# A change to a kernel

A Trainium2 kernel in raw Bass. Each change is traced through the code before it is run; then its result is given, and at the end why.

## The inputs

The reference program's inputs, by name, type and shape:

~~~text
x: float32 [4, 256, 128]
ctx_1024: float32 [4, 1601, 128]
mask_Bx1xSxS2_ff0: float32 [4, 1, 256, 1601]
L0_xattn_Wq: float32 [128, 128]
L0_xattn_bq: float32 [128]
L0_xattn_Wk: float32 [128, 128]
L0_xattn_bk: float32 [128]
L0_xattn_Wv: float32 [128, 128]
L0_xattn_bv: float32 [128]
L0_xattn_Wo: float32 [128, 128]
L0_xattn_bo: float32 [128]
L0_ffn_Wp: float32 [128, 128]
L0_ffn_sim_matrix: float32 [8, 128]
L0_ffn_temperature: float32 []
L0_ffn_W1: float32 [8, 128, 512]
L0_ffn_b1: float32 [8, 512]
L0_ffn_W2: float32 [8, 512, 128]
L0_ffn_b2: float32 [8, 128]
~~~

## The kernel

This version passes the check below. Parts that the changes do not touch are left out, as marked.

~~~python
from contextlib import ExitStack
import concourse.bass as bass
from concourse import mybir
ALU = mybir.AluOpType
ACT = mybir.ActivationFunctionType
AX_X = mybir.AxisListType.X
F32 = mybir.dt.float32
BF16 = mybir.dt.bfloat16
U32 = mybir.dt.uint32
P = 128
LN_EPS = 1e-5
L2_EPS = 1e-12
MASK_SCALE = -1e9
PARTS = 3
TERMS = [(0, 0), (0, 1), (0, 2), (1, 0), (1, 1), (2, 0)]
LAG = 2
def layer(nc, x, ctx_kv, mask, Wq, bq, Wk, bk, Wv, bv, Wo, bo, Wp, sim, temp, W1, b1, W2, b2, out):
    B, S, D = x.shape
    KV = ctx_kv.shape[1]
    E, _, F = W1.shape
    H = 16
    HD = D // H
    HG = 4
    PAIRS = H // 2
    PR = 2 * HD
    CROW = len(TERMS) * PR
    KROWS = CROW + PARTS
    NCH = -(-KV // P)
    KEYS = [min(P, KV - c * P) for c in range(NCH)]
    SLOTS = HG * NCH
    TT = S // P
    NT = B * TT
    FC = F // P
    EF = E * FC
    GW = D + E
    INV_SQRT_D = float(D) ** -0.5
    BANK = 512
# ... lines 38 to 57 stand in the diff
    BURST = [20, 36]
    DOWN = [21, 37]
    steps = list(before)
    at_slot = {}
    for b in range(B):
        for slot, kind, rel, part in during:
            if 0 <= b + rel < B and (kind, b + rel, part) not in before:
                at_slot[b, slot] = (len(steps), kind, b + rel, part)
                steps.append((kind, b + rel, part))
# ... lines 67 to 72 stand in the diff
        def psum(name, shape):
            return ctx.enter_context(nc.psum_tensor(name, shape, F32))
        def sem(name):
            return ctx.enter_context(nc.semaphore(name))
        xs = sb("xs", [P, NT, D])
        ctx_nat = sb("ctx_nat", [P, NCH, D])
        mask_nat = sb("mask_nat", [P, MB, TT, 2 * P])
        maskT = sb("maskT", [P, NCH, S])
# ... lines 81 to 87 stand in the diff
        probs = sb("probs", [P, 2, 4 * S])
# ... lines 89 to 95 stand in the diff
        b2_rows = sb("b2_rows", [E, D])
        sim_rows = sb("sim_rows", [E, D])
        simT = sb("simT", [P, E])
# ... lines 99 to 105 stand in the diff
        minus_half = sb("minus_half", [P, NT])
        iota8 = sb("iota8", [P, E])
        stats = sb("stats", [P, NT, 6])
        moments = sb("moments", [P, NT, 2])
# ... lines 110 to 122 stand in the diff
        gsc = sb("gsc", [P, TT, E])
        sumsq = sb("sumsq", [P, TT])
        rnorm = sb("rnorm", [P, TT])
        junk = sb("junk", [P, D])
# ... lines 127 to 135 left out
        combT = sb("combT", [E, S])
        hid = sb("hid", [P, HALF * FC, S])
        flat = hid[:, :, :].rearrange("p a s -> p (a s)")
        xn1 = flat[:, 0:NT * D]
        xn1T = flat[:, NT * D:NT * D + B * S]
# ... lines 141 to 146 left out
        score = [psum(f"score{i}", [P, 4 * S]) for i in range(2)]
# ... lines 148 to 156 stand in the diff
        out_done = sem("out_done")
        consts = sem("consts")
        pool_step = sem("pool_step")
# ... lines 160 to 166 stand in the diff
        pv_done = sem("pv_done")
        pv_taken = sem("pv_taken")
# ... lines 169 to 184 stand in the diff
        rnorm_ready = sem("rnorm_ready")
# ... lines 186 to 190 left out
        down_taken = sem("down_taken")
# ... lines 192 to 198 stand in the diff
        @block.sync
        def _(sp):
# ... lines 201 to 212 stand in the diff
                    k0, k1 = 2 * i * P, min(2 * (i + 1) * P, KV)
                    sp.dma_start(mask_nat[:, n % MB, :, 0:k1 - k0],
                                 mask[b, 0].rearrange("(t p) k -> p t k", p=P)[:, :, k0:k1]).then_inc(mask_in[n % MB], 16)
            def stack_keys(b, hg):
                sp.wait_ge(ksplit_done, b + 1)
                if b > 0:
                    sp.wait_ge(scored, (b - 1) * SLOTS + (hg + 1) * NCH)
                for pair in (2 * hg, 2 * hg + 1):
                    for t, (kp, _) in enumerate(TERMS):
                        sp.dma_start(kstack[t * PR:(t + 1) * PR, pair, :],
                                     kpart[kp][pair * PR:(pair + 1) * PR, :]).then_inc(ks_in[hg], 16)
            def place_shift(b):
                sp.wait_ge(shift_ready, b + 1)
# ... lines 226 to 255 stand in the diff
                    sp.dma_start(w2[:, :, :], W2.rearrange("e (c p) d -> p (e c) d", p=P)).then_inc(w2_in, 16)
                    load_ctx(1)
                if b + 1 < B:
                    stack_keys(b + 1, 0)
                    stack_keys(b + 1, 1)
                    if b + 2 < B:
# ... lines 262 to 268 stand in the diff
                    sp.dma_start(out[b - 1].rearrange("(t p) d -> p t d", p=P),
                                 xs[:, (b - 1) * TT:b * TT, :]).then_inc(out_done, 16)
            sp.wait_ge(result_ready, B)
            sp.dma_start(out[B - 1].rearrange("(t p) d -> p t d", p=P), xs[:, (B - 1) * TT:, :]).then_inc(out_done, 16)
            sp.wait_ge(out_done, 16 * B)
        @block.gpsimd
        def _(pool):
            chain = [0]
            def link(ins):
                chain[0] += 1
                ins.then_inc(pool_step, 1)
                pool.wait_ge(pool_step, chain[0])
            link(nc.gpsimd.memset(ident[:, :], 0.0))
# ... lines 282 to 303 stand in the diff
                pool.wait_ge(kstat_done, b + 1)
                link(nc.gpsimd.tensor_tensor(kT[:, :], kT[:, :], kpart[0][:, :], ALU.subtract))
# ... lines 306 to 313 stand in the diff
                        pool.dma_start(qstack[t * PR:(t + 1) * PR, :, pair],
                                       qhalf[qp][pair * PR:(pair + 1) * PR]).then_inc(qs_in[hg], 16)
            pool.wait_ge(sq_pool, 1)
            nc.gpsimd.tensor_tensor(tiny[0:E, 3:4], tiny[0:E, 2:3], minus_half[0:E, 0:1],
                                    ALU.pow).then_inc(rsim_ready, 1)
# ... lines 319 to 330 left out
        def _(pe):
            ffn_uses = [0]
            ffn_owner = []
            def ffn_bank():
                n = ffn_uses[0]
                ffn_uses[0] += 1
                if n >= 2:
                    who, count = ffn_owner[n - 2]
# ... lines 339 to 357 stand in the diff
                    pe.wait_ge(ctx_in, 32 * (b + 1))
                    for j, c in enumerate(range(4 * i, min(4 * i + 4, NCH))):
# ... lines 360 to 370 stand in the diff
                                                start=True, stop=True)
                elif kind == "maskT":
                    n4 = b * NM2 + i
                    pe.wait_ge(mask_in[n4 % MB], 16 * (n4 // MB + 1))
                    for j, c in enumerate(range(2 * i, min(2 * i + 2, NCH))):
                        k = KEYS[c]
                        for t in range(TT):
                            at = j * S + t * P
                            last = nc.tensor.transpose(misc[0:k, at:at + P], mask_nat[:, n4 % MB, t, j * P:j * P + k],
# ... lines 380 to 409 stand in the diff
                elif kind == "combT":
                    pe.wait_ge(comb_ready, b + 1)
# ... lines 412 to 417 stand in the diff
                last.then_inc(misc_full, 1)
            def scores(b, hg, ch):
                g = b * SLOTS + hg * NCH + ch
                if ch == 0:
                    pe.wait_ge(ks_in[hg], 16 * 2 * len(TERMS) * (b + 1))
# ... lines 423 to 458 left out
            def down(b, h, u):
# ... lines 460 to 465 left out
                for c in range(FC):
                    last = nc.tensor.matmul(bank[:, 0:D], hid[:, e * FC + c, t * P:(t + 1) * P],
                                            w2[:, (h * HALF + e) * FC + c, :], start=(c == 0), stop=(c == FC - 1))
                last.then_inc(ffn_full, 1)
# ... lines 470 to 476 stand in the diff
                    scores(b, slot // NCH, slot % NCH)
# ... lines 478 to 495 left out
            for u in range(DOWNS):
                down(B - 1, 1, u)
# ... lines 498 to 512 stand in the diff
                        nc.scalar.activation(junk[:, :], misc[:, t * GW:t * GW + D], ACT.Square,
                                             accum_out=sumsq[:, t:t + 1]).then_inc(sq_done, 1)
                        act.wait_ge(sq_done, b * TT + t + 1)
# ... lines 516 to 524 left out
            def gelus(b, h):
                if b > 0 or h > 0:
                    act.wait_ge(ffn_full, (2 * b + h) * (UPS + DOWNS))
                for n in range(UPS):
                    use = (2 * b + h) * (UPS + DOWNS) + n
                    act.wait_ge(ffn_full, use + 1)
                    for j in range(2):
                        i = 2 * n + j
                        k = h * HALF * FC + i
# ... lines 534 to 539 stand in the diff
                for slot in range(SLOTS):
# ... lines 541 to 543 left out
                    if b > 0 and slot == 14:
# ... lines 545 to 551 stand in the diff
        @block.vector
        def _(dve):
            chain = [0]
            def link(ins):
                chain[0] += 1
                ins.then_inc(dve_step, 1)
                dve.wait_ge(dve_step, chain[0])
# ... lines 559 to 607 stand in the diff
                    w = c1 - c0
                    bvv = bv_all[0:k, :].rearrange("p (h d) -> p h d", d=HD)
# ... lines 610 to 671 stand in the diff
                    last = nc.vector.tensor_scalar(xn2[:, t, :], xs[:, b * TT + t, :], moments[:, t, 0:1],
# ... lines 673 to 675 left out
                last.then_inc(xn2_ready, 1)
# ... lines 677 to 685 left out
            def combine(b):
# ... lines 687 to 696 left out
                dve.sem_inc(comb_ready, 1)
            def add_mask(g):
# ... lines 699 to 704 stand in the diff
                m4 = bass.AP(m.tensor, m.offset, [list(m.ap[0]), [0, 4], list(m.ap[1])])
                nc.vector.tensor_tensor(masked[0:k, g % 2, :].rearrange("p (h s) -> p h s", h=4),
                                        score[g % 2][0:k, :].rearrange("p (h s) -> p h s", h=4), m4,
# ... lines 708 to 716 stand in the diff
                dve.wait_ge(ffn_full, use + 1)
                taken = (2 * b + h) * DOWNS + u
                if taken > 0:
                    dve.wait_ge(down_taken, taken)
# ... lines 721 to 759 stand in the diff
                    g = b * SLOTS + slot
                    if slot % NCH == LAG and g > LAG:
                        take_values(g // NCH - 1)
# ... lines 763 to 770 stand in the diff
                        if slot == 16:
# ... lines 772 to 812 left out
~~~

## The check

Each version is built for the chip and then run in the instruction-level simulator with its race detector on. The run must end, and the outputs must be finite and agree with the reference within bounds. A version can fail by a data race, a semaphore race, a deadlock, NaN or inf, wrong values, a read of memory that it has not written, or a refusal by the build. The simulator fills memory that was never written with NaN and refuses most reads of bytes that still belong to an earlier tile. The race detector takes semaphore waits and drains, with what follows from them, as order. Queue order serves between TensorE's matmuls and transposes, except in the row-tile case below; on another engine it does not order a compute instruction's write after an earlier compute instruction's read, whatever the distance. It also counts as data races, when nothing orders them, two engines on one PSUM bank and 32-partition quadrant, reads included; two matmuls from different row tiles of one tiling mode into one bank and quadrant; and two Pool instructions in which different Q7 cores both read or both write the same 16 partitions, the cores being counted from each operand's start partition. A wait on an engine's compute instruction covers its earlier compute instructions. Most reads of SBUF or PSUM bytes last written under another tensor's name are refused, padding included.

## Change 1, to the kernel above

~~~diff
--- before.py
+++ after.py
@@ -38,20 +38,20 @@
     NK4 = -(-NCH // 4)
     NM2 = -(-NCH // 2)
     MB = 3
-    before = ["bias", "x0", "x1", "q0", "q1"]
-    before = [(k, 0, 0) for k in ("bias",)] + [("x", 0, i) for i in range(NT // 4)] + \
-        [("q", 0, i) for i in range(B * S // BANK)] + [("ctxT", 0, i) for i in range(NK4)] + \
-        [("kT", 0, i) for i in range(NK4)] + [("shift", 0, 0)] + [("v", 0, i) for i in range(NK4)] + \
-        [("maskT", 0, i) for i in range(NM2)] + [("simT", 0, 0), ("WpT", 0, 0), ("WpSim", 0, 0)]
-    during = [(1, "v", 0, 2), (3, "v", 0, 3), (4, "rowsum", -1, 3), (5, "ctxT", 1, 0), (6, "wo", -1, 0),
-              (7, "ctxT", 1, 1), (9, "ctxT", 1, 2), (10, "xnT", -1, 0), (11, "ctxT", 1, 3), (12, "kT", 1, 0),
-              (13, "gate", -1, 0), (14, "kT", 1, 1), (15, "kT", 1, 2), (16, "kT", 1, 3), (17, "combT", -1, 0),
-              (18, "rowsum", 0, 0), (19, "b2", -1, 0), (24, "shift", 1, 0), (31, "rowsum", 0, 1),
-              (40, "maskT", 1, 0), (42, "maskT", 1, 1), (43, "rowsum", 0, 2), (44, "maskT", 1, 2),
+    before = [("bias", 0, 0)] + [("ctxT", 0, i) for i in range(NK4)] + [("kT", 0, i) for i in range(NK4)] + \
+        [("xnT0", 0, i) for i in range(NT // 4)] + [("q", 0, i) for i in range(B * S // BANK)] + \
+        [("shift", 0, 0)] + [("v", 0, i) for i in range(NK4)] + [("maskT", 0, i) for i in range(NM2)] + \
+        [("simT", 0, 0), ("WpT", 0, 0), ("WpSim", 0, 0)]
+    during = [(1, "v", 0, 2), (3, "v", 0, 3), (4, "oT", -1, 3), (5, "ctxT", 1, 0), (6, "onT", -1, 0),
+              (7, "ctxT", 1, 1), (8, "wo", -1, 0), (9, "ctxT", 1, 2), (10, "ctxT", 1, 3), (11, "xnT", -1, 0),
+              (12, "kT", 1, 0), (13, "gate", -1, 0), (14, "kT", 1, 1), (15, "kT", 1, 2), (16, "kT", 1, 3),
+              (17, "combT", -1, 0), (18, "oT", 0, 0), (19, "b2", -1, 0), (24, "shift", 1, 0), (31, "oT", 0, 1),
+              (40, "maskT", 1, 0), (42, "maskT", 1, 1), (43, "oT", 0, 2), (44, "maskT", 1, 2),
               (45, "v", 1, 0), (46, "maskT", 1, 3), (48, "maskT", 1, 4), (49, "v", 1, 1), (50, "maskT", 1, 5),
               (51, "maskT", 1, 6)]
-    after = [("rowsum", B - 1, 3), ("wo", B - 1, 0), ("xnT", B - 1, 0), ("gate", B - 1, 0),
+    after = [("oT", B - 1, 3), ("onT", B - 1, 0), ("wo", B - 1, 0), ("xnT", B - 1, 0), ("gate", B - 1, 0),
              ("combT", B - 1, 0), ("b2", B - 1, 0)]
+    BY_SCALAR = ("ctxT", "kT", "maskT", "onT")
     HALF = E // 2
     UPS = HALF * FC // 2
     DOWNS = HALF * TT
@@ -67,6 +67,8 @@
     first_after = len(steps)
     steps += after
     number = {s: n for n, s in enumerate(steps)}
+    by_scalar = [sum(k in BY_SCALAR for k, _, _ in steps[:n + 1]) for n in range(len(steps))]
+    by_vector = [n + 1 - by_scalar[n] for n in range(len(steps))]
     with ExitStack() as ctx:
         def sb(name, shape, dt=F32):
             return ctx.enter_context(nc.sbuf_tensor(name, shape, dt))
@@ -81,7 +83,8 @@
         ctxT = sb("ctxT", [P, KV])
         kT = sb("kT", [P, KV])
         kpart = [sb(f"kpart{i}", [P, KV], BF16) for i in range(PARTS)]
-        kstack = sb("kstack", [KROWS, PAIRS, KV], BF16)
+        kstack_flat = sb("kstack", [KROWS, PAIRS * KV], BF16)
+        kstack = kstack_flat[:, :].rearrange("r (p k) -> r p k", p=PAIRS)
         qstack = sb("qstack", [KROWS, B, PAIRS, 2, S], BF16)
         vals = sb("vals", [P, NCH, H, HD + 1])
         masked = sb("masked", [P, 2, 4 * S])
@@ -89,7 +92,7 @@
         w1 = sb("w1", [P, E, F])
         w2 = sb("w2", [P, EF, D])
         wq, wk, wv, wp = (sb(n, [P, D]) for n in ("wq", "wk", "wv", "wp"))
-        wo4 = sb("wo4", [P, HG, D])
+        wo = sb("wo", [P, D])
         bv_all, bo_all = sb("bv_all", [P, D]), sb("bo_all", [P, D])
         bias_rows = sb("bias_rows", [EF + 2, D])
         bias_cols = sb("bias_cols", [P, EF + 2])
@@ -99,7 +102,6 @@
         tiny = sb("tiny", [P, 16])
         wg = sb("wg", [P, GW])
         ident = sb("ident", [P, P])
-        sel = sb("sel", [P, P])
         blk = sb("blk", [P, H])
         negblk = sb("negblk", [P, H])
         half = sb("half", [P, 2])
@@ -110,13 +112,14 @@
         var_eps = sb("var_eps", [P, NT])
         rstd = sb("rstd", [P, NT])
         qs = sb("qs", [P, B * S])
-        kmax, kmin = sb("kmax", [P, 1]), sb("kmin", [P, 1])
-        ub = sb("ub", [P, 2, S])
+        kmax = sb("kmax", [P, 1])
+        ub = sb("ub", [P, S])
         shift = sb("shift", [H, S])
         shift_part = [sb(f"shift_part{i}", [H, S], BF16) for i in range(PARTS)]
         osum = sb("osum", [P, S])
-        rsum = sb("rsum", [P, S])
-        onorm = sb("onorm", [P, HG, S])
+        rsum = sb("rsum", [P, TT * 4])
+        onat = sb("onat", [P, TT, H, HD])
+        onT = sb("onT", [P, S])
         xn2 = sb("xn2", [P, TT, D])
         xn2T = sb("xn2T", [P, S])
         graw = sb("graw", [P, TT, E])
@@ -148,9 +151,16 @@
         pv = psum("pv", [P, BANK])
         misc = psum("misc", [P, BANK])
         ffn = [psum(f"ffn{i}", [P, BANK]) for i in range(2)]
+        free = [misc, ffn[0], ffn[1]] + [score[i][:, j * BANK:(j + 1) * BANK] for i in range(2) for j in range(2)]
+        def bank_of(n):
+            return free[n % len(free)] if n < len(before) else misc
+        def used_before(n):
+            if n < len(before):
+                return n - len(free) if n >= len(free) else None
+            return n - 1
         x_in, w_in, ctx_in, w1_in, w2_in = (sem(n) for n in ("x_in", "w_in", "ctx_in", "w1_in", "w2_in"))
         mask_in = [sem(f"mask_in{i}") for i in range(MB)]
-        wo_in = sem("wo_in")
+        k_in, q_in = sem("k_in"), sem("q_in")
         ks_in = [sem(f"ks_in{i}") for i in range(HG)]
         qs_in = [sem(f"qs_in{i}") for i in range(HG)]
         shift_in = sem("shift_in")
@@ -160,7 +170,8 @@
         dve_step = sem("dve_step")
         zeroed = sem("zeroed")
         misc_full = sem("misc_full")
-        misc_taken = sem("misc_taken")
+        act_took = sem("act_took")
+        dve_took = sem("dve_took")
         scored = sem("scored")
         masked_done = sem("masked_done")
         exp_done = sem("exp_done")
@@ -169,16 +180,11 @@
         ve_ready = sem("ve_ready")
         rstd_ready = sem("rstd_ready")
         xn1_ready = sem("xn1_ready")
-        half_ready = sem("half_ready")
-        ctxT_ready = sem("ctxT_ready")
-        kT_ready = sem("kT_ready")
         kstat_done = sem("kstat_done")
         ksplit_done = sem("ksplit_done")
         qhalf_ready = sem("qhalf_ready")
         ub_ready = sem("ub_ready")
         shift_ready = sem("shift_ready")
-        osum_ready = sem("osum_ready")
-        onorm_ready = sem("onorm_ready")
         xn2_ready = sem("xn2_ready")
         sq_done = sem("sq_done")
         sq_pool = sem("sq_pool")
@@ -192,7 +198,6 @@
         result_ready = sem("result_ready")
         sn_ready = sem("sn_ready")
         rsim_ready = sem("rsim_ready")
-        qT_ready = sem("qT_ready")
         block = ctx.enter_context(nc.Block())
         def rows(a, rep):
             return bass.AP(a.tensor, a.offset, [[0, rep]] + [list(d) for d in a.ap])
@@ -201,12 +206,12 @@
             def load_ctx(b):
                 full = (NCH - 1) * P
                 if b > 0:
-                    sp.wait_ge(ctxT_ready, NK4 * b)
+                    sp.wait_ge(misc_full, number["ctxT", b - 1, NK4 - 1] + 1)
                 sp.dma_start(ctx_nat[:, 0:NCH - 1, :],
                              ctx_kv[b, 0:full, :].rearrange("(c p) d -> p c d", p=P)).then_inc(ctx_in, 16)
                 sp.dma_start(ctx_nat[0:KEYS[-1], NCH - 1, :], ctx_kv[b, full:KV, :]).then_inc(ctx_in, 16)
-            def load_mask(b):
-                for i in range(NM2):
+            def load_mask(b, i0, i1):
+                for i in range(i0, i1):
                     n = b * NM2 + i
                     if n >= MB:
                         sp.wait_ge(misc_full, number["maskT", (n - MB) // NM2, (n - MB) % NM2] + 1)
@@ -226,30 +231,20 @@
                 for i in range(PARTS):
                     sp.dma_start(qstack[CROW + i:CROW + i + 1, b].rearrange("o p a s -> o (p a) s"),
                                  shift_part[i][:, :]).then_inc(shift_in, 16)
-            sp.dma_start(xs[:, :, :], x.rearrange("b (t p) d -> p (b t) d", p=P)).then_inc(x_in, 16)
             load_ctx(0)
-            for dst, src in ((wk, Wk), (wq, Wq), (wv, Wv)):
-                sp.dma_start(dst[:, :], src).then_inc(w_in, 16)
-            sp.dma_start(bias_rows[0:EF, :], b1.rearrange("e (c p) -> (e c) p", p=P)).then_inc(w_in, 16)
-            sp.dma_start(bias_rows[EF:EF + 1, :], rows(bq, 1)).then_inc(w_in, 16)
-            sp.dma_start(bias_rows[EF + 1:EF + 2, :], rows(bk, 1)).then_inc(w_in, 16)
-            sp.dma_start(bv_all[:, :], rows(bv, P)).then_inc(w_in, 16)
-            sp.dma_start(bo_all[:, :], rows(bo, P)).then_inc(w_in, 16)
-            sp.dma_start(b2_rows[:, :], b2).then_inc(w_in, 16)
-            sp.dma_start(sim_rows[:, :], sim).then_inc(w_in, 16)
-            sp.dma_start(wp[:, :], Wp).then_inc(w_in, 16)
-            sp.dma_start(tiny[:, 0:1], bass.AP(temp.tensor, temp.offset, [[0, P], [1, 1]])).then_inc(w_in, 16)
+            sp.dma_start(wk[:, :], Wk).then_inc(k_in, 16)
+            sp.dma_start(bias_rows[0:EF, :], b1.rearrange("e (c p) -> (e c) p", p=P)).then_inc(k_in, 16)
+            sp.dma_start(bias_rows[EF:EF + 1, :], rows(bq, 1)).then_inc(k_in, 16)
+            sp.dma_start(bias_rows[EF + 1:EF + 2, :], rows(bk, 1)).then_inc(k_in, 16)
+            load_mask(0, 0, MB)
             stack_keys(0, 0)
             place_shift(0)
-            load_mask(0)
-            for hg in range(1, HG):
-                stack_keys(0, hg)
+            stack_keys(0, 1)
+            load_mask(0, MB, NM2)
+            stack_keys(0, 2)
+            stack_keys(0, 3)
             for b in range(B):
                 if b == 0:
-                    sp.wait_ge(zeroed, 1)
-                    for j in range(4):
-                        sp.dma_start(wo4[32 * j:32 * j + HD, :, :],
-                                     Wo.rearrange("(g j r) n -> j r g n", g=HG, j=4)[j]).then_inc(wo_in, 16)
                     sp.dma_start(w1[:, :, :], W1.rearrange("e d f -> d e f")).then_inc(w1_in, 16)
                     for hg in range(HG):
                         sp.wait_ge(qs_in[hg], 16 * 2 * len(TERMS))
@@ -262,7 +257,7 @@
                         load_ctx(b + 2)
                     place_shift(b + 1)
                     stack_keys(b + 1, 2)
-                    load_mask(b + 1)
+                    load_mask(b + 1, 0, NM2)
                     stack_keys(b + 1, 3)
                 if b > 0:
                     sp.wait_ge(result_ready, b)
@@ -282,22 +277,20 @@
             nc.gpsimd.affine_select(out=ident[:, :], in_=ident[:, :], compare_op=ALU.not_equal, fill=1.0, base=0,
                                     pattern=[[-1, P]], channel_multiplier=1).then_inc(consts, 1)
             link(nc.gpsimd.memset(minus_half[:, :], -0.5))
-            pool.wait_ge(ve_ready, 1)
-            nc.gpsimd.tensor_tensor(rstd[:, :], var_eps[:, :], minus_half[:, :], ALU.pow).then_inc(rstd_ready, 1)
+            nc.gpsimd.memset(kstack_flat[CROW:KROWS, :].bitcast(U32),
+                             0x3F803F80).then_inc(consts, 1)
+            pool.wait_ge(consts, 2)
             link(nc.gpsimd.memset(blk[:, :], 1.0))
             link(nc.gpsimd.affine_select(out=blk[:, :], in_=blk[:, :], compare_op=ALU.is_ge, fill=0.0, base=0,
                                          pattern=[[-HD, H]], channel_multiplier=1))
             nc.gpsimd.affine_select(out=blk[:, :], in_=blk[:, :], compare_op=ALU.is_ge, fill=0.0, base=HD - 1,
                                     pattern=[[HD, H]], channel_multiplier=-1).then_inc(consts, 1)
-            link(nc.gpsimd.memset(sel[:, :], 0.0))
-            nc.gpsimd.affine_select(out=sel[:, :].rearrange("p (a c) -> p a c", a=4),
-                                    in_=sel[:, :].rearrange("p (a c) -> p a c", a=4), compare_op=ALU.not_equal,
-                                    fill=1.0, base=-HD, pattern=[[-32, 4], [0, 32]],
-                                    channel_multiplier=1).then_inc(consts, 1)
             nc.gpsimd.iota(iota8[:, :], pattern=[[1, E]], base=0, channel_multiplier=0,
                            allow_small_or_imprecise_dtypes=True).then_inc(consts, 1)
+            pool.wait_ge(ve_ready, 1)
+            nc.gpsimd.tensor_tensor(rstd[:, :], var_eps[:, :], minus_half[:, :], ALU.pow).then_inc(rstd_ready, 1)
             def split_keys(b):
-                pool.wait_ge(kT_ready, NK4 * (b + 1))
+                pool.wait_ge(act_took, by_scalar[number["kT", b, NK4 - 1]])
                 if b > 0:
                     pool.wait_ge(ks_in[HG - 1], 16 * 2 * len(TERMS) * b)
                 link(nc.gpsimd.tensor_copy(kpart[0][:, :], kT[:, :]))
@@ -306,8 +299,7 @@
                 link(nc.gpsimd.tensor_copy(kpart[1][:, :], kT[:, :]))
                 nc.gpsimd.tensor_tensor(kpart[2][:, :], kT[:, :], kpart[1][:, :],
                                         ALU.subtract).then_inc(ksplit_done, 1)
-            split_keys(0)
-            pool.wait_ge(qhalf_ready, 1)
+            pool.wait_ge(qhalf_ready, 2 * PARTS)
             for hg in range(HG):
                 for pair in (2 * hg, 2 * hg + 1):
                     for t, (_, qp) in enumerate(TERMS):
@@ -339,19 +331,26 @@
                     pe.wait_ge(gelu_done if who == "gelu" else down_taken, count)
                 return ffn[n % 2]
             def misc_step(n, kind, b, i):
-                if n > 0:
-                    pe.wait_ge(misc_taken, n)
+                m = used_before(n)
+                if m is not None:
+                    if steps[m][0] in BY_SCALAR:
+                        pe.wait_ge(act_took, by_scalar[m])
+                    else:
+                        pe.wait_ge(dve_took, by_vector[m])
+                misc = bank_of(n)
                 last = None
                 if kind == "bias":
-                    pe.wait_ge(w_in, 16 * 12)
-                    pe.wait_ge(consts, 1)
+                    pe.wait_ge(k_in, 16 * 4)
+                    pe.wait_ge(consts, 2)
                     last = nc.tensor.transpose(misc[:, 0:EF + 2], bias_rows[:, :], ident[0:EF + 2, 0:EF + 2])
-                elif kind == "x":
-                    pe.wait_ge(xn1_ready, 1)
+                elif kind == "xnT0":
+                    pe.wait_ge(xn1_ready, 4 * (i + 1))
                     for j in range(4):
                         c = 4 * i + j
                         last = nc.tensor.transpose(misc[:, j * P:(j + 1) * P], xn1[:, c * D:(c + 1) * D], ident[:, :])
                 elif kind == "q":
+                    pe.wait_ge(q_in, 16)
+                    pe.wait_ge(dve_took, by_vector[number["xnT0", 0, i]])
                     last = nc.tensor.matmul(misc[:, :], wq[:, :], xn1T[:, i * BANK:(i + 1) * BANK],
                                             start=True, stop=True)
                 elif kind == "ctxT":
@@ -360,11 +359,13 @@
                         k = KEYS[c]
                         last = nc.tensor.transpose(misc[:, j * P:j * P + k], ctx_nat[0:k, c, :], ident[0:k, 0:k])
                 elif kind == "kT":
-                    pe.wait_ge(ctxT_ready, NK4 * (b + 1))
+                    pe.wait_ge(act_took, by_scalar[number["ctxT", b, NK4 - 1]])
                     k0, k1 = i * BANK, min((i + 1) * BANK, KV)
                     last = nc.tensor.matmul(misc[:, 0:k1 - k0], wk[:, :], ctxT[:, k0:k1], start=True, stop=True)
                 elif kind == "v":
-                    pe.wait_ge(ctxT_ready, NK4 * (b + 1))
+                    if b == 0:
+                        pe.wait_ge(w_in, 16 * 8)
+                    pe.wait_ge(act_took, by_scalar[number["ctxT", b, NK4 - 1]])
                     for j, c in enumerate(range(4 * i, min(4 * i + 4, NCH))):
                         k = KEYS[c]
                         last = nc.tensor.matmul(misc[0:k, j * P:(j + 1) * P], ctxT[:, c * P:c * P + k], wv[:, :],
@@ -380,30 +381,35 @@
                                                        ident[:, :])
                 elif kind == "shift":
                     pe.wait_ge(ub_ready, b + 1)
-                    last = nc.tensor.matmul(misc[0:H, 0:S], negblk[:, :], ub[:, 1, :], start=True, stop=True)
+                    last = nc.tensor.matmul(misc[0:H, 0:S], negblk[:, :], ub[:, :], start=True, stop=True)
                 elif kind == "simT":
                     pe.wait_ge(sn_ready, 1)
                     last = nc.tensor.transpose(misc[:, 0:E], sim_rows[:, :], ident[0:E, 0:E])
                 elif kind == "WpT":
                     last = nc.tensor.transpose(misc[:, 0:D], wp[:, :], ident[:, :])
                 elif kind == "WpSim":
+                    pe.wait_ge(dve_took, by_vector[number["simT", 0, 0]])
                     last = nc.tensor.matmul(misc[:, 0:E], wp[:, :], simT[:, :], start=True, stop=True)
-                elif kind == "rowsum":
-                    pe.wait_ge(osum_ready, b * HG + i + 1)
-                    pe.wait_ge(consts, 3)
-                    last = nc.tensor.matmul(misc[:, 0:S], sel[:, :], osum[:, :], start=True, stop=True)
+                elif kind == "oT":
+                    pe.wait_ge(pv_taken, b * HG + i + 1)
+                    for t in range(TT):
+                        last = nc.tensor.transpose(misc[:, t * P:(t + 1) * P], osum[:, t * P:(t + 1) * P], ident[:, :])
+                elif kind == "onT":
+                    pe.wait_ge(dve_took, by_vector[number["oT", b, HG - 1]])
+                    for t in range(TT):
+                        last = nc.tensor.transpose(misc[:, t * P:(t + 1) * P],
+                                                   onat[:, t].rearrange("p h d -> p (h d)"), ident[:, :])
                 elif kind == "wo":
-                    pe.wait_ge(wo_in, 16 * 4)
-                    pe.wait_ge(onorm_ready, HG * (b + 1))
+                    pe.wait_ge(act_took, by_scalar[number["onT", b, 0]])
                     for t in range(TT):
-                        for hg in range(HG):
-                            last = nc.tensor.matmul(misc[:, t * D:(t + 1) * D], onorm[:, hg, t * P:(t + 1) * P],
-                                                    wo4[:, hg, :], start=(hg == 0), stop=(hg == HG - 1))
+                        last = nc.tensor.matmul(misc[:, t * D:(t + 1) * D], onT[:, t * P:(t + 1) * P], wo[:, :],
+                                                start=True, stop=True)
                 elif kind == "xnT":
                     pe.wait_ge(xn2_ready, b + 1)
                     for t in range(TT):
                         last = nc.tensor.transpose(misc[:, t * P:(t + 1) * P], xn2[:, t, :], ident[:, :])
                 elif kind == "gate":
+                    pe.wait_ge(dve_took, by_vector[number["xnT", b, 0]])
                     for t in range(TT):
                         last = nc.tensor.matmul(misc[:, t * GW:(t + 1) * GW], xn2T[:, t * P:(t + 1) * P], wg[:, :],
                                                 start=True, stop=True)
@@ -412,6 +418,7 @@
                     for t in range(TT):
                         last = nc.tensor.transpose(misc[0:E, t * P:(t + 1) * P], comb[:, t, :], ident[:, :])
                 elif kind == "b2":
+                    pe.wait_ge(dve_took, by_vector[number["combT", b, 0]])
                     for t in range(TT):
                         last = nc.tensor.matmul(misc[:, t * D:(t + 1) * D], combT[:, t * P:(t + 1) * P],
                                                 b2_rows[:, :], start=True, stop=True)
@@ -470,7 +477,9 @@
                 ffn_owner.append(("down", (2 * b + h) * DOWNS + u + 1))
             for n, (kind, b, i) in enumerate(before):
                 misc_step(n, kind, b, i)
-            pe.wait_ge(zeroed, 2)
+                pe.wait_ge(zeroed, 1)
+            pe.wait_ge(act_took, by_scalar[len(before) - 1])
+            pe.wait_ge(dve_took, by_vector[len(before) - 1])
             for b in range(B):
                 for slot in range(SLOTS):
                     g = b * SLOTS + slot
@@ -498,15 +507,29 @@
         @block.scalar
         def _(act):
             def misc_step(n, kind, b, i):
+                misc = bank_of(n)
+                if kind in BY_SCALAR:
+                    act.wait_ge(misc_full, n + 1)
                 if kind == "ctxT":
-                    act.wait_ge(misc_full, n + 1)
                     if b > 0 and i == 0:
                         act.wait_ge(misc_full, number["v", b - 1, NK4 - 1] + 1)
                     k0, k1 = i * BANK, min((i + 1) * BANK, KV)
-                    act.wait_ge(ctxT_ready, NK4 * b + i) if NK4 * b + i > 0 else None
-                    nc.scalar.activation(ctxT[:, k0:k1], misc[:, 0:k1 - k0], ACT.Copy).then_inc(ctxT_ready, 1)
-                    act.wait_ge(ctxT_ready, NK4 * b + i + 1)
-                    act.sem_inc(misc_taken, 1)
+                    nc.scalar.activation(ctxT[:, k0:k1], misc[:, 0:k1 - k0], ACT.Copy).then_inc(act_took, 1)
+                elif kind == "kT":
+                    if b > 0 and i == 0:
+                        act.wait_ge(ksplit_done, b)
+                    elif b == 0 and i == 0:
+                        act.wait_ge(dve_took, 1)
+                    k0, k1 = i * BANK, min((i + 1) * BANK, KV)
+                    nc.scalar.activation(kT[:, k0:k1], misc[:, 0:k1 - k0], ACT.Identity,
+                                         bias=bias_cols[:, EF + 1:EF + 2]).then_inc(act_took, 1)
+                elif kind == "maskT":
+                    c0, c1 = 2 * i, min(2 * i + 2, NCH)
+                    k = KEYS[c1 - 1]
+                    nc.scalar.activation(maskT[0:k, c0:c1, :].rearrange("p c s -> p (c s)"),
+                                         misc[0:k, 0:(c1 - c0) * S], ACT.Copy, scale=MASK_SCALE).then_inc(act_took, 1)
+                elif kind == "onT":
+                    nc.scalar.activation(onT[:, :], misc[:, 0:S], ACT.Copy).then_inc(act_took, 1)
                 elif kind == "gate":
                     act.wait_ge(misc_full, n + 1)
                     for t in range(TT):
@@ -534,6 +557,12 @@
                         last = nc.scalar.activation(hid[:, i, :], ffn[use % 2][:, j * S:(j + 1) * S], ACT.Gelu,
                                                     bias=bias_cols[:, k:k + 1])
                     last.then_inc(gelu_done, 1)
+            act.dma_start(xs[:, :, :], x.rearrange("b (t p) d -> p (b t) d", p=P)).then_inc(x_in, 16)
+            act.dma_start(wq[:, :], Wq).then_inc(q_in, 16)
+            for dst, src in ((wv[:, :], Wv), (bv_all[:, :], rows(bv, P)), (bo_all[:, :], rows(bo, P)),
+                             (b2_rows[:, :], b2), (sim_rows[:, :], sim), (wp[:, :], Wp), (wo[:, :], Wo),
+                             (tiny[:, 0:1], bass.AP(temp.tensor, temp.offset, [[0, P], [1, 1]]))):
+                act.dma_start(dst, src).then_inc(w_in, 16)
             for n, (kind, b, i) in enumerate(before):
                 misc_step(n, kind, b, i)
             for b in range(B):
@@ -545,7 +574,8 @@
                         weigh(b - 1)
                     if b > 0 and slot in BURST:
                         gelus(b - 1, BURST.index(slot))
-            misc_step(first_after + 3, *steps[first_after + 3])
+            for n in range(first_after, len(steps)):
+                misc_step(n, *steps[n])
             weigh(B - 1)
             gelus(B - 1, 0)
             gelus(B - 1, 1)
@@ -559,49 +589,48 @@
             def moments_of(tile, n):
                 link(nc.vector.bn_stats(stats[:, n, :], tile))
                 link(nc.vector.bn_aggr(moments[:, n, :], stats[:, n, :]))
+            def split_keys_first():
+                dve.wait_ge(act_took, by_scalar[number["kT", 0, NK4 - 1]])
+                link(nc.vector.tensor_copy(kpart[0][:, :], kT[:, :]))
+                link(nc.vector.tensor_tensor(kT[:, :], kT[:, :], kpart[0][:, :], ALU.subtract))
+                link(nc.vector.tensor_copy(kpart[1][:, :], kT[:, :]))
+                nc.vector.tensor_tensor(kpart[2][:, :], kT[:, :], kpart[1][:, :],
+                                        ALU.subtract).then_inc(ksplit_done, 1)
+            def key_extremes(b):
+                dve.wait_ge(act_took, by_scalar[number["kT", b, NK4 - 1]])
+                nc.vector.tensor_reduce(kmax[:, :], kT[:, :], AX_X, ALU.max,
+                                        apply_absolute_value=True).then_inc(kstat_done, 1)
+            def bound(b):
+                dve.wait_ge(kstat_done, b + 1)
+                link(nc.vector.tensor_scalar(ub[:, :], qs[:, b * S:(b + 1) * S], kmax[:, :], None, ALU.mult))
+                nc.vector.scalar_tensor_tensor(out=ub[:, :], in0=ub[:, :], scalar=-1.0, in1=ub[:, :],
+                                               op0=ALU.mult, op1=ALU.max).then_inc(ub_ready, 1)
             def misc_step(n, kind, b, i):
-                if kind == "ctxT":
+                if kind in BY_SCALAR:
                     return
+                misc = bank_of(n)
                 dve.wait_ge(misc_full, n + 1)
                 if kind == "bias":
-                    nc.vector.tensor_copy(bias_cols[:, :], misc[:, 0:EF + 2]).then_inc(misc_taken, 1)
-                elif kind == "x":
-                    nc.vector.tensor_copy(xn1T[:, i * BANK:(i + 1) * BANK], misc[:, :]).then_inc(misc_taken, 1)
+                    nc.vector.tensor_copy(bias_cols[:, :], misc[:, 0:EF + 2]).then_inc(dve_took, 1)
+                elif kind == "xnT0":
+                    nc.vector.tensor_copy(xn1T[:, i * BANK:(i + 1) * BANK], misc[:, :]).then_inc(dve_took, 1)
                 elif kind == "q":
                     if i == 0:
-                        dve.wait_ge(misc_taken, 1)
+                        dve.wait_ge(dve_took, 1)
                     sl = slice(i * BANK, (i + 1) * BANK)
                     nc.vector.tensor_scalar(qs[:, sl], misc[:, :], bias_cols[:, EF:EF + 1], INV_SQRT_D, ALU.add,
-                                            ALU.mult).then_inc(misc_taken, 1)
-                    dve.wait_ge(misc_taken, n + 1)
+                                            ALU.mult).then_inc(dve_took, 1)
                     if i == B * S // BANK - 1:
+                        dve.wait_ge(dve_took, by_vector[n])
                         link(nc.vector.tensor_copy(qpart[0], qs[:, :]))
                         link(nc.vector.tensor_tensor(qrest, qs[:, :], qpart[0], ALU.subtract))
                         link(nc.vector.tensor_copy(qpart[1], qrest))
                         link(nc.vector.tensor_tensor(qpart[2], qrest, qpart[1], ALU.subtract))
                         for part in range(PARTS):
                             for a in range(2):
-                                last = nc.vector.tensor_scalar(
+                                nc.vector.tensor_scalar(
                                     qhalf[part][:, :, a, :], qpart[part].rearrange("p (b s) -> p b s", b=B),
-                                    half[:, a:a + 1], None, ALU.mult)
-                                link(last)
-                        dve.sem_inc(qhalf_ready, 1)
-                elif kind == "kT":
-                    if b > 0:
-                        dve.wait_ge(ksplit_done, b)
-                    k0, k1 = i * BANK, min((i + 1) * BANK, KV)
-                    nc.vector.tensor_scalar(kT[:, k0:k1], misc[:, 0:k1 - k0], bias_cols[:, EF + 1:EF + 2], None,
-                                            ALU.add).then_inc(kT_ready, 1)
-                    dve.wait_ge(kT_ready, NK4 * b + i + 1)
-                    dve.sem_inc(misc_taken, 1)
-                    if i == NK4 - 1:
-                        link(nc.vector.tensor_reduce(kmax[:, :], kT[:, :], AX_X, ALU.max))
-                        link(nc.vector.tensor_reduce(kmin[:, :], kT[:, :], AX_X, ALU.min))
-                        dve.sem_inc(kstat_done, 1)
-                        q = qs[:, b * S:(b + 1) * S]
-                        link(nc.vector.tensor_scalar(ub[:, 0, :], q, kmax[:, :], None, ALU.mult))
-                        nc.vector.scalar_tensor_tensor(out=ub[:, 1, :], in0=q, scalar=kmin[:, :], in1=ub[:, 0, :],
-                                                       op0=ALU.mult, op1=ALU.max).then_inc(ub_ready, 1)
+                                    half[:, a:a + 1], None, ALU.mult).then_inc(qhalf_ready, 1)
                 elif kind == "v":
                     c0, c1 = 4 * i, min(4 * i + 4, NCH)
                     k = KEYS[c1 - 1]
@@ -610,62 +639,57 @@
                     bvv = bass.AP(bvv.tensor, bvv.offset, [list(bvv.ap[0]), [0, w]] + [list(d) for d in bvv.ap[1:]])
                     nc.vector.tensor_tensor(vals[0:k, c0:c1, :, 0:HD],
                                             misc[0:k, 0:w * D].rearrange("p (c h d) -> p c h d", c=w, d=HD),
-                                            bvv, ALU.add).then_inc(misc_taken, 1)
-                elif kind == "maskT":
-                    c0, c1 = 2 * i, min(2 * i + 2, NCH)
-                    k = KEYS[c1 - 1]
-                    if b > 0:
-                        dve.wait_ge(masked_done, b * SLOTS - NCH + c1)
-                    nc.vector.tensor_scalar(maskT[0:k, c0:c1, :],
-                                            misc[0:k, 0:(c1 - c0) * S].rearrange("p (c s) -> p c s", s=S),
-                                            MASK_SCALE, None, ALU.mult).then_inc(misc_taken, 1)
+                                            bvv, ALU.add).then_inc(dve_took, 1)
                 elif kind == "shift":
                     if b > 0:
                         dve.wait_ge(shift_in, 16 * PARTS * b)
-                    link(nc.vector.tensor_copy(shift[:, :], misc[0:H, 0:S]))
-                    dve.sem_inc(misc_taken, 1)
+                    nc.vector.tensor_copy(shift[:, :], misc[0:H, 0:S]).then_inc(dve_took, 1)
+                    dve.wait_ge(dve_took, by_vector[n])
                     link(nc.vector.tensor_copy(shift_part[0][:, :], shift[:, :]))
                     link(nc.vector.tensor_tensor(shift[:, :], shift[:, :], shift_part[0][:, :], ALU.subtract))
                     link(nc.vector.tensor_copy(shift_part[1][:, :], shift[:, :]))
                     nc.vector.tensor_tensor(shift_part[2][:, :], shift[:, :], shift_part[1][:, :],
                                             ALU.subtract).then_inc(shift_ready, 1)
                 elif kind == "simT":
-                    nc.vector.tensor_copy(simT[:, :], misc[:, 0:E]).then_inc(misc_taken, 1)
+                    nc.vector.tensor_copy(simT[:, :], misc[:, 0:E]).then_inc(dve_took, 1)
                 elif kind == "WpT":
-                    nc.vector.tensor_copy(wg[:, 0:D], misc[:, 0:D]).then_inc(misc_taken, 1)
+                    nc.vector.tensor_copy(wg[:, 0:D], misc[:, 0:D]).then_inc(dve_took, 1)
                 elif kind == "WpSim":
-                    nc.vector.tensor_copy(wg[:, D:GW], misc[:, 0:E]).then_inc(misc_taken, 1)
-                elif kind == "rowsum":
-                    link(nc.vector.reciprocal(rsum[:, :], misc[:, 0:S]))
-                    dve.sem_inc(misc_taken, 1)
+                    nc.vector.tensor_copy(wg[:, D:GW], misc[:, 0:E]).then_inc(dve_took, 1)
+                elif kind == "oT":
+                    o = misc[:, 0:S].rearrange("p (t r) -> p t r", r=32)
+                    link(nc.vector.reciprocal(rsum[:, :], o[:, :, HD]))
                     if i == 0 and b > 0:
-                        dve.wait_ge(misc_full, number["wo", b - 1, 0] + 1)
-                    nc.vector.tensor_tensor(onorm[:, i, :], osum[:, :], rsum[:, :],
-                                            ALU.mult).then_inc(onorm_ready, 1)
+                        dve.wait_ge(misc_full, number["onT", b - 1, 0] + 1)
+                    r = bass.AP(rsum[:, :].tensor, rsum[:, :].offset,
+                                [list(rsum[:, :].ap[0]), [4, TT], [1, 4], [0, HD]])
+                    nc.vector.tensor_tensor(onat[:, :, 4 * i:4 * i + 4, :],
+                                            misc[:, 0:S].rearrange("p (t j r) -> p t j r", t=TT, r=32)[:, :, :, 0:HD],
+                                            r, ALU.mult).then_inc(dve_took, 1)
                 elif kind == "wo":
-                    for t in range(TT):
-                        n2 = b * TT + t
-                        link(nc.vector.tensor_tensor(xs[:, n2, :], xs[:, n2, :], misc[:, t * D:(t + 1) * D], ALU.add))
-                    dve.sem_inc(misc_taken, 1)
+                    at = slice(b * TT, (b + 1) * TT)
+                    nc.vector.tensor_tensor(xs[:, at, :], xs[:, at, :],
+                                            misc[:, 0:TT * D].rearrange("p (t d) -> p t d", t=TT),
+                                            ALU.add).then_inc(dve_took, 1)
+                    dve.wait_ge(dve_took, by_vector[n])
                     for t in range(TT):
                         moments_of(xs[:, b * TT + t, :], t)
                     nc.vector.tensor_scalar(var_eps[:, 0:TT], moments[:, 0:TT, 1], LN_EPS, None,
                                             ALU.add).then_inc(ve_ready, 1)
                 elif kind == "xnT":
-                    nc.vector.tensor_copy(xn2T[:, :], misc[:, 0:S]).then_inc(misc_taken, 1)
+                    nc.vector.tensor_copy(xn2T[:, :], misc[:, 0:S]).then_inc(dve_took, 1)
                 elif kind == "gate":
                     dve.wait_ge(sq_done, TT * (b + 1))
-                    link(nc.vector.tensor_copy(graw[:, :, :],
-                                               misc[:, 0:TT * GW].rearrange("p (t g) -> p t g", t=TT)[:, :, D:GW]))
-                    dve.sem_inc(misc_taken, 1)
+                    nc.vector.tensor_copy(graw[:, :, :], misc[:, 0:TT * GW].rearrange(
+                        "p (t g) -> p t g", t=TT)[:, :, D:GW]).then_inc(dve_took, 1)
                     nc.vector.tensor_scalar(sumsq[:, :], sumsq[:, :], L2_EPS ** 2, None, ALU.max).then_inc(sq_pool, 1)
                 elif kind == "combT":
-                    nc.vector.tensor_copy(combT[:, :], misc[0:E, 0:S]).then_inc(misc_taken, 1)
+                    nc.vector.tensor_copy(combT[:, :], misc[0:E, 0:S]).then_inc(dve_took, 1)
                 elif kind == "b2":
-                    for t in range(TT):
-                        n2 = b * TT + t
-                        link(nc.vector.tensor_tensor(xs[:, n2, :], xs[:, n2, :], misc[:, t * D:(t + 1) * D], ALU.add))
-                    dve.sem_inc(misc_taken, 1)
+                    at = slice(b * TT, (b + 1) * TT)
+                    nc.vector.tensor_tensor(xs[:, at, :], xs[:, at, :],
+                                            misc[:, 0:TT * D].rearrange("p (t d) -> p t d", t=TT),
+                                            ALU.add).then_inc(dve_took, 1)
             def normalise(b):
                 dve.wait_ge(rstd_ready, b + 2)
                 for t in range(TT):
@@ -699,6 +723,8 @@
                 b, ch = g // SLOTS, g % NCH
                 k = KEYS[ch]
                 dve.wait_ge(scored, g + 1)
+                if g % SLOTS < NCH:
+                    dve.wait_ge(act_took, by_scalar[number["maskT", b, ch // 2]])
                 if g >= 2:
                     dve.wait_ge(exp_done, g - 1)
                 m = maskT[0:k, ch, :]
@@ -708,9 +734,9 @@
                                         ALU.add).then_inc(masked_done, 1)
             def take_values(hgn):
                 dve.wait_ge(pv_done, (hgn + 1) * NCH)
-                link(nc.vector.tensor_copy(osum[:, :], pv[:, 0:S]))
-                dve.sem_inc(pv_taken, 1)
-                dve.sem_inc(osum_ready, 1)
+                if hgn > 0:
+                    dve.wait_ge(misc_full, number["oT", (hgn - 1) // HG, (hgn - 1) % HG] + 1)
+                nc.vector.tensor_copy(osum[:, :], pv[:, 0:S]).then_inc(pv_taken, 1)
             def take_down(b, h, u):
                 e, t = h * HALF + u // TT, u % TT
                 use = (2 * b + h) * (UPS + DOWNS) + UPS + u
@@ -721,39 +747,51 @@
                 n2 = b * TT + t
                 nc.vector.scalar_tensor_tensor(out=xs[:, n2, :], in0=ffn[use % 2][:, 0:D], scalar=comb[:, t, e:e + 1],
                                                in1=xs[:, n2, :], op0=ALU.mult, op1=ALU.add).then_inc(down_taken, 1)
-            link(nc.vector.memset(wo4[:, :, :], 0.0))
-            dve.sem_inc(zeroed, 1)
+            link(nc.vector.memset(vals[:, :, :, HD:HD + 1], 1.0))
+            nc.vector.memset(pv[:, :], 0.0).then_inc(zeroed, 1)
             dve.wait_ge(x_in, 16)
             for n in range(NT):
-                moments_of(xs[:, n, :], n)
+                nc.vector.bn_stats(stats[:, n, :], xs[:, n, :]).then_inc(dve_step, 1)
+            chain[0] += NT
+            for n in range(NT):
+                dve.wait_ge(dve_step, chain[0] - NT + n + 1)
+                nc.vector.bn_aggr(moments[:, n, :], stats[:, n, :]).then_inc(dve_step, 1)
+            chain[0] += NT
+            dve.wait_ge(dve_step, chain[0])
             nc.vector.tensor_scalar(var_eps[:, :], moments[:, :, 1], LN_EPS, None, ALU.add).then_inc(ve_ready, 1)
-            link(nc.vector.memset(pv[:, :], 0.0))
-            dve.sem_inc(zeroed, 1)
-            link(nc.vector.memset(vals[:, :, :, HD:HD + 1], 1.0))
-            link(nc.vector.memset(kstack[CROW:KROWS, :, :], 1.0))
-            dve.wait_ge(consts, 2)
+            misc_step(0, *steps[0])
+            dve.wait_ge(consts, 3)
             link(nc.vector.tensor_scalar(negblk[:, :], blk[:, :], -1.0, None, ALU.mult))
             for a in range(2):
                 link(nc.vector.tensor_reduce(half[:, a:a + 1], blk[:, :].rearrange("p (h a) -> p a h", a=2)[:, a, :],
                                              AX_X, ALU.add))
             dve.wait_ge(rstd_ready, 1)
             for n in range(NT):
-                link(nc.vector.tensor_scalar(xn1[:, n * D:(n + 1) * D], xs[:, n, :], moments[:, n, 0:1],
-                                             rstd[:, n:n + 1], ALU.subtract, ALU.mult))
-            dve.sem_inc(xn1_ready, 1)
-            dve.wait_ge(w_in, 16 * 12)
-            for n in range(NT):
-                link(nc.vector.tensor_tensor(xs[:, n, :], xs[:, n, :], bo_all[:, :], ALU.add))
-            link(nc.vector.reciprocal(tiny[:, 1:2], tiny[:, 0:1]))
-            link(nc.vector.tensor_tensor(junk[0:E, :], sim_rows[:, :], sim_rows[:, :], ALU.mult))
-            link(nc.vector.tensor_reduce(tiny[0:E, 4:5], junk[0:E, :], AX_X, ALU.add))
-            nc.vector.tensor_scalar(tiny[0:E, 2:3], tiny[0:E, 4:5], L2_EPS ** 2, None, ALU.max).then_inc(sq_pool, 1)
+                nc.vector.tensor_scalar(xn1[:, n * D:(n + 1) * D], xs[:, n, :], moments[:, n, 0:1],
+                                        rstd[:, n:n + 1], ALU.subtract, ALU.mult).then_inc(xn1_ready, 1)
             for n, (kind, b, i) in enumerate(before):
+                if kind == "shift":
+                    key_extremes(0)
+                    split_keys_first()
+                    bound(0)
+                if kind == "v" and i == 0:
+                    dve.wait_ge(w_in, 16 * 8)
                 if kind == "simT":
+                    link(nc.vector.reciprocal(tiny[:, 1:2], tiny[:, 0:1]))
+                    link(nc.vector.tensor_tensor(junk[0:E, :], sim_rows[:, :], sim_rows[:, :], ALU.mult))
+                    link(nc.vector.tensor_reduce(tiny[0:E, 4:5], junk[0:E, :], AX_X, ALU.add))
+                    nc.vector.tensor_scalar(tiny[0:E, 2:3], tiny[0:E, 4:5], L2_EPS ** 2, None,
+                                            ALU.max).then_inc(sq_pool, 1)
+                    xv = xs[:, :, :]
+                    bov = bass.AP(bo_all[:, :].tensor, bo_all[:, :].offset,
+                                  [list(bo_all[:, :].ap[0]), [0, NT], [1, D]])
+                    dve.wait_ge(xn1_ready, NT)
+                    link(nc.vector.tensor_tensor(xv, xv, bov, ALU.add))
                     dve.wait_ge(rsim_ready, 1)
-                    link(nc.vector.tensor_scalar(sim_rows[:, :], sim_rows[:, :], tiny[0:E, 3:4], None, ALU.mult))
-                    dve.sem_inc(sn_ready, 1)
-                misc_step(n, kind, b, i)
+                    nc.vector.tensor_scalar(sim_rows[:, :], sim_rows[:, :], tiny[0:E, 3:4], None,
+                                            ALU.mult).then_inc(sn_ready, 1)
+                if n > 0:
+                    misc_step(n, kind, b, i)
             dve.wait_ge(consts, 4)
             for b in range(B):
                 for slot in range(SLOTS):
@@ -763,8 +801,11 @@
                     add_mask(g)
                     if (b, slot) in at_slot:
                         misc_step(*at_slot[b, slot])
+                    if b + 1 < B and slot == 20:
+                        key_extremes(b + 1)
+                        bound(b + 1)
                     if b > 0:
-                        if slot == 8:
+                        if slot == 10:
                             normalise(b - 1)
                         if slot == 14:
                             choose(b - 1)
~~~

### Trace

1. Hunks in order.
 - Step tables: `before` is reordered, `rowsum` becomes `oT` plus `onT`, and `BY_SCALAR`, `by_scalar`, `by_vector` are new.
 - Buffers: `kstack_flat`, `wo`, `onat`, `onT`, single `ub`; `sel`, `wo4`, `kmin`, `onorm` go.
 - PSUM: `bank_of` rotates the opening steps over seven banks.
 - Semaphores: `act_took`, `dve_took`, `k_in`, `q_in` replace `misc_taken`, `ctxT_ready`, `kT_ready`, `osum_ready`, `onorm_ready`.
 - SP: fewer loads, and the mask load is split. Pool: `kstack` ones by a U32 memset; batch 0's split leaves.
 - PE: new waits, `oT`/`onT`/`wo`. Scalar: takes `kT`, `maskT`, `onT`, issues loads.
 - Vector: abs-max bound, unlinked loops, `b2` and `wo` as one add each, `take_values` unlinked.

2. Sizes. The `during` table gives NK4 = 4, NM2 = 7 and last slot 51, so NCH = 13 and SLOTS = 52. D = 128, HD = 8, PR = 16, CROW = 96, KROWS = 99. The old `x0, x1` list gives NT = 8, TT = 2, S = 256, B = 4. `before` holds 1+4+4+2+2+1+4+7+3 = 28 steps, n = 0 to 27.

3. Does bank rotation collide? `free` has 7 banks. Step 0 uses `misc`, step 7 reuses it and waits on step 0 (`dve_took` 1). Step 27 waits on step 20. Step 28 uses `misc`, last used by step 21; before the main loop PE waits `act_took, by_scalar[27]` and `dve_took, by_vector[27]`, so scores and ffn banks are also free. Each engine walks steps in n order, so the counts are exact.

4. Does any consumer lose its producer wait now that the wait is n-7? `q` waits for its `xnT0`; `kT` and `v` wait for ctxT 3 through `act_took`; `WpSim` waits for `simT`, and WpT with WpSim is covered by the final wait; `gate`, `b2` and `wo` have explicit waits. `kT` on Scalar waits `dve_took` 1 for `bias_cols`. Closed.

5. Is the `kstack` memset right? Rows 96..98, 0x3F803F80 as U32: bits 29 down to 7 span 23 bits, so even an fp32 path holds it exactly, and each half is bf16 1.0. PE waits `consts` 2 before any score. SP writes rows 0..95 and no others of `kstack`. The operand start, partition 96, is legal.

6. Does batch 0's key split race? `key_extremes(0)` reads `kT`, then the linked copy to `kpart[0]` is waited for and covers that read before `kT` is overwritten. `bound(0)` waits `kstat_done` 1. `ksplit_done` gets its first increment from Vector and later ones from Pool; Pool's `split_keys(1)` needs `kstat_done` 2, a later Vector instruction, so the order is fixed.

7. Is `ub` overwritten early? `bound(b+1)` runs at slot 20; the previous `shift` was taken by Vector after `misc_full` at slot 24 of the batch before. PE's next `shift` at 24 waits `ub_ready`. The new bound |q|·max|k| is looser but still an upper bound, and finite.

8. `maskT` on Scalar drops `dve.wait_ge(masked_done, ...)`. Chunks 0 and 1 are last read at slots 39 and 40 and rewritten at 40; 10 and 11 at 49 and 50, rewritten at 50; 12 at 51. This fits if Scalar's exp of that slot comes first. Those lines (541 to 543) are left out; the table is cut exactly for that order. Readers wait through the new `act_took` line in `add_mask`.

9. Values path. `take_values(0)` at slot 15, `oT(0,0)` at 18; `take_values(1)` at 28 waits `misc_full` of `oT(0,0)`. `take_values(3)` comes at slot 2 of the next batch, `oT(-1,3)` at 4. `pv` was zeroed, so padding rows transpose as zeros. `o[:, :, HD]` has TT*4 = 8 columns, matching `rsum`; `r` steps 4, 1, 0. The multiply has one PSUM input. `rsum` reuse is covered because the next `misc_full` follows PE's wait on the preceding step. `onat` and `onT` reuse follow `misc_full`.

10. Loads: `k_in` 4, `q_in` 1, `w_in` 8 DMAs, each waited at its full total. SP's mask loads 3..6 wait `misc_full` of maskT steps that need only the first loads; no cycle is seen.

11. Unlinked Vector code. `bn_stats` to `bn_aggr` has waits by count. The `bo` add waits `xn1_ready` 8. `graw` is followed by `sq_pool`, so `rnorm_ready` would cover it. `wo` adds into `xs` and then has `dve.wait_ge(dve_took, by_vector[n])`.

12. `b2` adds into the same `xs` rows, with `.then_inc(dve_took, 1)` and no wait. The removed form linked each add. Next, `take_down` has `in1=xs[:, n2, :]` and writes it. Does something wait for the add? The Trainium skill (VectorE) states that the DRAIN does not make a same-engine read-after-write safe without a semaphore.

13. Middle batch: `b2` at slot 19, bursts from slot 20. `gelus` on Scalar follows slot 20's exp, which waits for `add_mask(20)`, issued after `b2`; then `gelu_done`, PE's down, `ffn_full`, `take_down`. Subject to the left-out Scalar lines, this closes.

14. Last batch: `b2` is the last step of `after`. No later `misc_step` waits `dve_took` for it. Scalar goes from its `after` steps to `weigh(B - 1)` and `gelus(B - 1, 0)`; no slot and no `add_mask` follow. `gelus` waits `ffn_full`. The ffn banks wait on `gelu_done` or `down_taken`; `take_down` with taken = 2·3·DOWNS waits earlier downs, issued before `b2`. `ffn_full` proves PE's matmul finished, not the `xs` add. So `take_down(B-1, 0, 0)` reads `xs[:, 6, :]` with no printed wait after the add's write. Vector's closing section is left out (772 to 812), but it was written for a linked `b2` and had no cause to wait.

15. Weighing: rotation, key split, mask and transpose paths all close on printed lines or on a matched slot table. The one exposed access is the last batch's `xs` read and write in `take_down` after the unwaited `b2` add. It is an ordering matter whatever the timing, so the forecast is a data race on `xs`, with some doubt from the left-out closing lines.

Verdict before the run: it fails with a data race (chance of passing: 37 in 100).

### Result

The version failed with a data race.

~~~text
RaceCondition: Single-core race (core 0)
READ(xs) without proper synchronization with prior op WRITE(xs) which is DVE instruction #530, but this READ is only synchronized with DVE instructions through #529.
Prior Instruction I-5698 : DVE TensorTensor wait:S[misc_full]>=128 out=[dt.float32@xs_set+768:[[1024, 128], [1, 256]]] in=[dt.float32@xs_set+768:[[1024, 128], [1, 256]], dt.float32@misc_set:[[512, 128], [1, 256]]] op=AluOpType.add  update:S[dve_took]++1
Current Instruction I-5701 : DVE TensorScalarPtr wait:S[down_taken]>=48 out=[dt.float32@xs_set+768:[[1024, 128], [1, 128]]] in=[dt.float32@ffn0_set:[[512, 128], [1, 128]], dt.float32@comb_set:[[16, 128], [1, 1]], dt.float32@xs_set+768:[[1024, 128], [1, 128]]] op0=AluOpType.mult reverse0=False op1=AluOpType.add reverse1=False apply_transpose=False is_tensor_scalar_addr=False is_scalar_tensor_tensor=True is_tensor_tensor_scan=False negate_second_output=False  update:S[down_taken]++1
~~~

## Trying a fix

Steps 12 and 14 found it: I-5698 is the last batch's `b2` add, writing `xs` from offset 768 = 6 * D. I-5701 is `take_down(B - 1, 0, 0)`, whose `down_taken` wait for 48 is on an earlier down, issued before the add, and so does not cover the add. A `dve_took` wait must follow the add, as in `wo`.

~~~diff
--- before.py
+++ after.py
@@ -691,4 +691,5 @@
                                             misc[:, 0:TT * D].rearrange("p (t d) -> p t d", t=TT),
                                             ALU.add).then_inc(dve_took, 1)
+                    dve.wait_ge(dve_took, by_vector[n])
             def normalise(b):
                 dve.wait_ge(rstd_ready, b + 2)
~~~

Vector takes its steps in order with one `dve_took` increment each, so `by_vector[n]` is exactly the count after this add. The wait orders both tile rows before any `take_down` and needs nothing from another engine afterwards, so it cannot deadlock. The run had already reached the last misc step without another race. What remains open is the tail of the last batch, partly left out, and the numerical comparison with the looser bound. Chance of passing: 93 in 100.

The patched version passed the check.

The run confirms that the added wait closes the last batch's race and that no second fault lay behind it in the simulator; the patched version was not run on a chip. The patch cures the fault and keeps the single add. In the three earlier batches the wait also holds Vector's next instruction until the add ends, an overlap given up where slot 20's mask add already supplied the order, if the left-out Scalar lines are as step 13 takes them. The printed code shows no other place to mend.

## Why change 1 failed

The rule is the check's, that queue order does not serve on Vector, and the Trainium skill's: DRAIN does not make a same-engine read-after-write safe. Before the change each `b2` add went through `link`, whose wait on `dve_step` followed it.

Harm on a chip is unclear: the measured staleness concerns a `[P,1]` statistic or a tail read by the next op, while here the first half of the add's output is read after a PE and Scalar chain, which does not itself wait for the add.

The trace in hindsight. The forecast was right, decided by steps 12 and 14, which named the pair and `taken` = 2·3·DOWNS. Three steps are loose in detail, without harm. Step 2's sizes are right, but the old `x0, x1` list alone does not give TT, S and B; the message's `xs` row of 1024 and add of 256 elements, at D = 128, do. Step 10 says mask loads 3..6 wait for maskT steps that need only the first loads, but load 6 waits for maskT 3, which needs load 3; there is still no cycle. Step 7 puts the previous `shift` at slot 24 of the batch before, but for `bound(1)` it is the opening `shift` step, which Vector also took after `misc_full`. Steps 8 and 13 rest on Scalar's left-out slot lines, step 11 on an unseen `rnorm_ready` wait, and step 14 guessed the left-out Vector closing section "had no cause to wait"; the message settles that guess. That the patched version passes supports steps 8 and 11 on the simulator only. The middle-batch reads in step 13 were not reported before the last batch, which agrees with its closing. The trace named no second fault, and the passing run shows none.

To carry over. When a linked Vector write becomes one that only increments a semaphore, look for what orders it before the next Vector read or write of those bytes: a wait on that count, a wait on a later Vector compute instruction, an explicit drain, or a chain of waits through other engines that starts from one of these. Also check the last batch separately, where no later slot or step supplies the order by accident.
